# A change to a kernel

A Trainium2 kernel in raw Bass. Each change is traced through the code before it is run; then its result is given, and at the end why.

## The inputs

From the reference program:

~~~python
kernel_name = 'mk_audio_tower_d1_tok_audfeat512_r4_846b75'
~~~

The reference program's inputs, by name, type and shape:

~~~text
x: float32 [64, 125, 32]
L0_tok_W: float32 [128, 512]
L0_tok_b: float32 [128]
L0_attn_Wq: float32 [128, 128]
L0_attn_bq: float32 [128]
L0_attn_Wk: float32 [128, 128]
L0_attn_bk: float32 [128]
L0_attn_Wv: float32 [128, 128]
L0_attn_bv: float32 [128]
L0_attn_Wo: float32 [128, 128]
L0_attn_bo: float32 [128]
L0_attn_gamma: float32 [128]
L0_attn_beta: float32 [128]
L0_ffn_rc_w1: float32 [128, 128, 3]
L0_ffn_rc_b1: float32 [128]
L0_ffn_rc_w2: float32 [10, 128, 3]
L0_ffn_rc_b2: float32 [10]
L0_ffn_sh_w1: float32 [512, 128, 9]
L0_ffn_sh_b1: float32 [512]
L0_ffn_sh_w2: float32 [128, 512, 1]
L0_ffn_sh_b2: float32 [128]
L0_ffn_e_w1: float32 [10, 128, 512]
L0_ffn_e_b1: float32 [10, 512]
L0_ffn_e_w2: float32 [10, 512, 128]
L0_ffn_e_b2: float32 [10, 128]
L0_ffn_ln_g: float32 [128]
L0_ffn_ln_b: float32 [128]
~~~

## The kernel

This version passes the check below. Parts that the changes do not touch are left out, as marked.

~~~python
from contextlib import ExitStack
import numpy as np
import concourse.bass as bass
from concourse import mybir
F32 = mybir.dt.float32
F32R = mybir.dt.float32r
BF16 = mybir.dt.bfloat16
I32 = mybir.dt.int32
U32 = mybir.dt.uint32
ALU = mybir.AluOpType
ACT = mybir.ActivationFunctionType
AX = mybir.AxisListType
P = 128
B, LX, FEATS = 64, 125, 32
STRIDE, PATCH = 8, 16
T = 1 + (LX - PATCH) // STRIDE
N = B * T
NT = N // P
D = 128
# ... lines 20 to 24 left out
E, DHID = 10, 512
HC = DHID // P
KSH, KRC = 9, 3
HALVES = [(0, 512), (512, N)]
# ... lines 29 to 43 left out
TILES = [range(0, 4), range(4, NT)]
# ... lines 45 to 49 left out
TILE_RANGE = [slice(0, 4), slice(4, NT)]
# ... lines 51 to 55 left out
XW, X_ID, X_GATE = D + 2, D, D + 1
R_TOK, R_GAMMA, R_RC2, R_LNG, R_LNB, R_IOTA, R_PLACE = range(7)
R_N = 7
IOTA_E, IOTA_P, IOTA_B, IOTA_T = 0, 16, 32, 64
FAR = 100.0
NEG = -3.0e38
TOP = 2
# ... lines 63 to 68 left out
HW = N // 2
FHALVES = [(0, HW), (HW, N)]
WB = 2 * DHID + HC
W2, B1 = DHID, 2 * DHID
NB = (TOP * N + E * (P - 1)) // P
NR = 8
LOADS = [(0, 2), (2, 6), (6, 14), (14, NB)]
EARLY = 4
X_BANK, Y_BANK = 4, 5
# ... lines 78 to 83 stand in the diff
M_ORDER = (1, 2, 0, 3)
M_BANK = [{1: 0, 2: 1, 0: 2, 3: 3}, {1: 4, 2: 6, 0: 7, 3: 5}]
GATE_BANK = 4
PAIRS = {1: (0, NP), 0: (1, NP), 2: (0, NP - 1)}
def conv_pieces(taps, half):
    lo, hi = FHALVES[half]
    mid = taps // 2
    out = []
    for tap in [mid] + [k for k in range(taps) if k != mid]:
        d = (tap - mid) * B
        a, b = max(lo, -d), min(hi, N - d)
# ... lines 95 to 97 left out
def build(nc, xT, wtok, wqkvo, wrc1, wrc2, wsh1, wsh2, wexp, b2sh, cols, rows, brow, ident, upper, spare_ids, out):
    with ExitStack() as ctx:
        def sb(name, shape, dt=F32, scope=ctx):
            return scope.enter_context(nc.sbuf_tensor(name, shape, dt))
        sems = {}
        def S(name):
            if name not in sems:
                sems[name] = ctx.enter_context(nc.semaphore(name))
            return sems[name]
# ... lines 107 to 123 left out
        rows_s = sb("rows_s", [P, R_N, D])
        ident_s = sb("ident_s", [P, P])
# ... lines 126 to 128 left out
        b2sh_s = sb("b2sh_s", [NT * (E + 1), N])
        zero_s = sb("zero_s", [P, D])
        spare_id = sb("spare_id", [P, NB, XW - D])
        tsh = raw[:, 0:HC * N].rearrange("p (c n) -> p c n", c=HC)
# ... lines 133 to 135 left out
        c1 = [raw[:, a:a + HW] for a in ((T + 4 + NDSF) * B, HC * N)]
        h = sb("h", [P, NT, D])
        x1 = sb("x1", [P, NT, D])
        hbeta = sb("hbeta", [P, NT, D])
        xnT = sb("xnT", [P, N])
        cT = sb("cT", [P, N])
        gatesT = cT[0:NT * (E + 1), 0:P]
        on, h2, zt = x1, h, xnT[:].rearrange("p (i d) -> p i d", d=D)
        spare = xT_s[:].rearrange("p a j b -> p (a j b)")
        x3e = spare[:, 0:TOP * NT * XW].rearrange("p (k i d) -> p k i d", k=TOP, d=XW)
        x3 = x3e[:, 0, :, 0:D]
# ... lines 147 to 150 left out
        rstd = sb("rstd", [P, 4, NT])
# ... lines 152 to 168 left out
        ctx_s = sb("ctx_s", [P, N], F32, att)
# ... lines 170 to 176 left out
        tb = sb("tb", [P, NTT, HC, P])
        yb = sb("yb", [P, NY, D])
        xb = sb("xb", [P, NB, XW])
        xid = sb("xid", [P, NB], I32)
        xTb = sb("xTb", [P, 2, P])
        eb = wu12[:].rearrange("p u g n -> p (u g n)")[:, 0:NEB * HC * P].rearrange("p (j c n) -> p j c n", j=NEB, c=HC)
        xh = sb("xh", [P, N], F32R)
        xl = sb("xl", [P, N], F32R)
        gel_s = sb("gel_s", [P, 2])
# ... lines 186 to 193 stand in the diff
        top8 = sb("top8", [P, NT, 8])
        top8_e = sb("top8_e", [P, NT, 8], U32)
        pick = sb("pick", [P, TOP, NT, E])
        both = sb("both", [P, NT + 1, E], BF16)
        over = sb("over", [P, E, NT])
        nblk = sb("nblk", [P, E + 1])
        bends = sb("bends", [P, E + 1])
        bst, bend = bends[:, 0:E], bends[:, 1:E + 1]
        place = sb("place", [P, NT, E])
        placed = sb("placed", [P, TOP, NT, E])
        slot = sb("slot", [P, TOP * NT], I32)
        past = sb("past", [1, NB, E])
# ... lines 206 to 213 stand in the diff
        gates = sb("gates", [P, NT, E + 1])
        xs_dram = nc.dram_tensor("xs_rows", (NB * P, XW), F32, kind="Internal").ap()
        ys_dram = nc.dram_tensor("ys_rows", ((TOP * N + NB * P), D), F32, kind="Internal").ap()
        psum = ctx.enter_context(nc.psum_tensor("psum", [P, 8, 512], F32))
        ps = [psum[:, i, :] for i in range(8)]
        block = ctx.enter_context(nc.Block())
        def halves(ap):
            return ap.rearrange("p (h n) -> p h n", h=2)
# ... lines 222 to 225 left out
        def tiles3(ap, n):
            return ap[:, 0:n * D].rearrange("p (i d) -> p i d", d=D)
# ... lines 228 to 231 left out
        h_t, x1_t, x3_t, on_t, h2_t, z_t, zt_t = (tile_list(t) for t in (h, x1, x3, on, h2, z, zt))
        o_ps = bank_tiles((0, 1), O_TILES)
        h2_ps = bank_tiles(H2_BANKS, LN_GROUPS)
        z_ps = bank_tiles(Z_BANKS, TILES)
        def y_ps(j):
            return ps[U_BANKS[NB % NU] if j == NB - 2 else Y_BANK][:, 0:D]
        by_tap = ps[4][:, 2 * (KRC + 1) * E:(NT + 2) * (KRC + 1) * E].rearrange("p (i k e) -> p i k e", k=KRC + 1, e=E)
        def ln_tiles(n, k):
            return (GROUPS, LN_GROUPS, LN_GROUPS, TILES)[n][k]
# ... lines 241 to 266 left out
        def product_qk(engine, h):
            q_ap = qt[:, h, :].rearrange("p (r e) -> p r e", e=DH) if h in POOL_QK else qkv(0, h)
            if h in E_OUTER:
                k_ap = kt[:, h, :].rearrange("p (e o s) -> p e o s", o=1, s=T).broadcast_to([P, DH, T, T])
                q_ap = q_ap.rearrange("p r (e o) -> p e r o", o=1).broadcast_to([P, DH, T, T])
                o_ap = prod[:, h, :].rearrange("p (e r s) -> p e r s", r=T, s=T)
            else:
                k_ap = kt[:, h, :].rearrange("p (o s e) -> p o s e", o=1, e=DH).broadcast_to([P, T, T, DH])
                q_ap = q_ap.rearrange("p r (o e) -> p r o e", o=1).broadcast_to([P, T, T, DH])
                o_ap = prod[:, h, :].rearrange("p (r s e) -> p r s e", s=T, e=DH)
            return engine.tensor_tensor(o_ap, q_ap, k_ap, ALU.mult)
        def product_pv(engine, h):
            if h in S_INNER:
                e_ap = weight(h).rearrange("p r (o s) -> p r o s", o=1).broadcast_to([P, T, DH, T])
                v_ap = vt[:, h, :].rearrange("p (o e s) -> p o e s", o=1, s=T).broadcast_to([P, T, DH, T])
                o_ap = pv[:, h, :].rearrange("p (r e s) -> p r e s", e=DH, s=T)
            else:
                e_ap = weight(h).rearrange("p r (s o) -> p s r o", o=1).broadcast_to([P, T, T, DH])
                v_ap = vt[:, h, :].rearrange("p (s o e) -> p s o e", o=1, e=DH).broadcast_to([P, T, T, DH])
                o_ap = pv[:, h, :].rearrange("p (s r e) -> p s r e", r=T, e=DH)
            return engine.tensor_tensor(o_ap, e_ap, v_ap, ALU.mult)
        def fetch(engine, queue, hf, k):
            a, b = TILES[hf][0], TILES[hf][-1] + 1
            engine.dma_start(yg[:, k, a:b, :], ys_dram[k * N:(k + 1) * N, :].rearrange("(p i) d -> p i d", i=NT)[:, a:b, :])\
                .then_inc(S(f"yg_{queue}{hf}"), 16)
        def store(engine, hf, k):
            a, b = TILES[hf][0], TILES[hf][-1] + 1
            engine.dma_start(out[:, HT * k + a:HT * k + b, :], z[k * B:(k + 1) * B, a:b, :]).then_inc(S("stored"), 16)
        @block.sync
        def _(sp):
            for k, tiles in enumerate(X_PARTS):
                a = X_PARTS[k - 1] + 1 if k else 0
                b = tiles + 1
                sp.dma_start(xT_s[:, :, a:b], xT[:, :, a:b]).then_inc(S(f"ld_x{k}"), 16)
            sp.dma_start(wqkvo_s[:], wqkvo).then_inc(S("ld_qkvo"), 16)
            sp.dma_start(rows_s[:, R_TOK + 1:, :], rows[:, R_TOK + 1:, :]).then_inc(S("ld_cst"), 16)
            for dst, src in ((cols_s, cols), (upper_s, upper)):
                sp.dma_start(dst[:], src).then_inc(S("ld_cst"), 16)
            sp.dma_start(wu12[:, 0], wsh1[:, 1]).then_inc(S("ld_mid"), 16)
            for k in range(2):
                sp.dma_start(raw02[:, k], wsh1[:, 2 * k]).then_inc(S("ld_outer"), 16)
            sp.dma_start(wsh2_s[:], wsh2).then_inc(S("ld_sh2"), 16)
            sp.dma_start(wrc1_s[:], wrc1).then_inc(S("ld_rc"), 16)
            sp.dma_start(wrc2_s[:], wrc2).then_inc(S("ld_rc"), 16)
            sp.dma_start(spare_id[:], spare_ids).then_inc(S("ld_spare"), 16)
            sp.wait_ge(S("pool_cst"), 4)
            xs_fill = xs_dram.rearrange("(j p) d -> p j d", p=P)
            sp.dma_start(xs_fill[:, :, 0:D], zero_s[:].rearrange("p (o d) -> p o d", o=1).broadcast_to([P, NB, D])).then_inc(S("xs_zero"), 16)
            ys_fill = ys_dram[0:TOP * N, :].rearrange("(j p) d -> p j d", p=P)
            sp.dma_start(ys_fill, zero_s[:].rearrange("p (o d) -> p o d", o=1).broadcast_to([P, TOP * NT, D])).then_inc(S("ys_zero"), 16)
            sp.wait_ge(S("ld_spare"), 16)
            sp.dma_start(xs_fill[:, :, D:XW], spare_id[:]).then_inc(S("xs_zero"), 16)
            def load_weights(j):
                if j >= NR:
                    sp.wait_ge(S("down_mm"), j - NR + 1)
                e = sp.value_load(own[0:1, j:j + 1], min_val=0, max_val=E - 1)
                sp.dma_start(wring[:, j % NR, :], wexp[bass.ds(e, 1), :, :].rearrange("e p n -> p (e n)")).then_inc(S(f"ld_w{j % NR}"), 16)
            sp.wait_ge(S("own_done"), 1)
            for j in range(EARLY):
                load_weights(j)
            sp.dma_start(b2sh_s[:], b2sh).then_inc(S("ld_b2"), 16)
            sp.wait_ge(S("scattered"), 16 * TOP * NT)
            for k, (a, b) in enumerate(LOADS):
                sp.dma_start(xb[:, a:b, :], xs_dram[a * P:b * P, :].rearrange("(j p) d -> p j d", p=P)).then_inc(S(f"ld_xb{k}"), 16)
            sp.wait_ge(S("m3_mm"), HC)
            for j in range(EARLY, NR):
                load_weights(j)
# ... lines 334 to 340 stand in the diff
                sp.wait_ge(S(f"out_done{hf}"), len(TILES[hf]))
                store(sp, hf, 0)
            sp.wait_ge(S("stored"), 16 * 4)
        @block.gpsimd
        def _(pool):
            pool.memset(ones_b[:], 1.0).then_inc(S("pool_cst"), 1)
            pool.memset(ones_f[:], 1.0).then_inc(S("pool_cst"), 1)
            pool.memset(brow_hl[:].bitcast(F32), 0.0).then_inc(S("brow_zero"), 1)
            pool.memset(mhalf[:], -0.5).then_inc(S("pool_cst"), 1)
            pool.memset(zero_s[:], 0.0).then_inc(S("pool_cst"), 1)
            pool.wait_ge(S("pool_cst"), 4)
            def inv_std(n, k):
                pool.wait_ge(S("var_done"), ln_count(n, k))
                sl = tile_range(n, k)
                pool.tensor_tensor(rstd[:, n, sl], veps[:, n, sl], mhalf[:, sl], ALU.pow).then_inc(S("rstd_done"), 1)
            pool.wait_ge(S("brow_hi"), 1)
            low_row = slice(ROW_LO, ROW_LO + 1)
            pool.tensor_tensor(brow_hl[low_row], brow_s[low_row], brow_hl[low_row], ALU.subtract).then_inc(S("brow_lo"), 1)
            pool.wait_ge(S("brow_lo"), 1)
            for k in range(len(GROUPS)):
                inv_std(0, k)
                if k != 1:
                    sl = tile_range(0, k)
                    pool.tensor_scalar(minus_mean[:, sl], mv[:, 0, sl, 0], -1.0, None, ALU.mult).then_inc(S("mean_done"), 1)
                    pool.wait_ge(S("mean_done"), (k + 2) // 2)
                    pool.wait_ge(S("rstd_done"), k + 1)
                    pool.tensor_tensor(nmr[:, 0, sl], minus_mean[:, sl], rstd[:, 0, sl], ALU.mult).then_inc(S("nmr0_done"), 1)
            for n, hd in enumerate(POOL_QK):
# ... lines 369 to 371 left out
            def add_weights(k):
                pool.dma_start(wu12[:], raw02[:, k:k + 1].broadcast_to([P, 2, 3, DHID]), accum_op=ALU.add).then_inc(S("wu_sum"), 16)
# ... lines 374 to 386 left out
            pool.tensor_copy(x3e[:, :, :, X_ID], cols_s[:, C_ID:C_ID + TOP * NT].rearrange("p (k i) -> p k i", k=TOP))\
                .then_inc(S("id_done"), 1)
            pool.wait_ge(S("rch_done"), 1)
            pool.tensor_tensor(wrc1_l[:], wrc1_s[:], wrc1_h[:], ALU.subtract).then_inc(S("rc_split"), 1)
            pool.wait_ge(S("wu_h_done"), 2)
            pool.tensor_tensor(wu03_l[:, 0], raw02[:, 0], wu_h[:, 0], ALU.subtract).then_inc(S("wu_l_pool"), 1)
            outer = [t.rearrange("p g n -> p (g n)") for t in (wu03_l[:, 1], raw02[:, 1], wu_h[:, 3])]
            for k in range(3):
                part = slice(k * DHID, (k + 1) * DHID)
                pool.tensor_tensor(*(t[:, part] for t in outer), ALU.subtract).then_inc(S("wu_l_pool"), 1)
# ... lines 397 to 401 left out
            pool.tensor_tensor(wu12_l[:, 0], wu12[:, 0], wu_h[:, 1], ALU.subtract).then_inc(S("wu1_l"), 1)
            pool.wait_ge(S("xs_zero"), 32)
            pool.wait_ge(S("id_done"), 1)
            pool.wait_ge(S("x3_copied"), 1)
            pool.wait_ge(S("gk_done"), 2)
            for n in range(TOP * NT):
                pool.wait_ge(S("slot_done"), n // NT + 1)
                pool.indirect_dma_start(xs_dram, bass.IndirectOffsetOnAxis(ap=slot[:, n:n + 1], axis=0), x3e[:, n // NT, n % NT, :], None)\
                    .then_inc(S("scattered"), 16)
            for k, (a, b) in enumerate(LOADS):
                pool.wait_ge(S(f"ld_xb{k}"), 16)
                pool.tensor_copy(xid[:, a:b], xb[:, a:b, X_ID]).then_inc(S("xid_done"), 1)
# ... lines 414 to 423 stand in the diff
                    sl = slice(tiles[0], tiles[-1] + 1)
                    pool.tensor_tensor(rstd[:, 3, sl], veps[:, 3, sl], mhalf[:, sl], ALU.pow).then_inc(S(f"rstd3_{k}"), 1)
        @block.tensor
        def _(pe):
            mm = nc.tensor.matmul
            def keep_going(n, bank):
                for _ in range(n):
                    mm(ps[bank], ones_b[:], ones_b[:].rearrange("p (o d) -> p o d", o=1).broadcast_to([P, 4, P]), start=True, stop=True)
            def tokenise(i):
                for k, tiles in enumerate(X_PARTS):
                    if i == (X_PARTS[k - 1] if k else 0):
                        pe.wait_ge(S(f"ld_x{k}"), 16)
                g = [k for k, tiles in enumerate(GROUPS) if i in tiles][0]
                col = (i - GROUPS[g][0]) * D
                for k in range(KP):
                    a = i + k // 2
                    ins = mm(ps[g][:, col:col + D], xT_s[:, k % 2, a], wtok_s[:, k, :], start=(k == 0), stop=(k == KP - 1))
                if i == GROUPS[g][-1]:
                    ins.then_inc(S("tok_mm"), 1)
            def x3_transposes(k):
                for n, i in enumerate(LN_GROUPS[k]):
# ... lines 445 to 449 left out
                    ins = nc.tensor.transpose(ps[X3_BANKS[k]][:, col:col + P], x3[:, i, :], ident_s[:])
                ins.then_inc(S("x3T_mm"), 1)
            def bias_row(n, o_ap, tiles, start):
                mm(o_ap, ones_r[:], brow_hl[:, n:n + 1, :].broadcast_to([P, len(tiles), D]), start=start, stop=False)
            def project(n, bank, col, tiles):
                for i in tiles:
                    a = col + (i - tiles[0]) * D
                    ins = mm(ps[bank][:, a:a + D], xnT[:, i * P:(i + 1) * P], wqkvo_s[:, n, :], start=False, stop=(i == tiles[-1]))
# ... lines 458 to 466 left out
            def normalised(g):
# ... lines 468 to 471 left out
                for i in GROUPS[g]:
                    col = (i - GROUPS[g][0]) * P
                    ins = nc.tensor.transpose(ps[XT_BANK[g]][:, col:col + P], x1[:, i, :], ident_s[:])
# ... lines 475 to 511 left out
            def sum_outer(o_ap, src, n):
                w = DH * SS // n
                for k in range(n):
                    ins = mm(o_ap, ident_s[:], src[:, k * w:(k + 1) * w], start=(k == 0), stop=(k == n - 1))
# ... lines 516 to 531 left out
            def residual(bank, src, tiles):
                mm(ps[bank][:, 0:len(tiles) * D], ident_s[:], src[:, tiles[0]:tiles[-1] + 1, :], start=True, stop=False)
            pe.wait_ge(S("sub_done"), 3)
            pe.wait_ge(S("inv_done"), 4)
            def context_transposes(k):
                for i in O_TILES[k]:
                    pe.wait_ge(S("ctx_done"), (H * (i + 1) - 1) // T + 1)
                    col = (i - O_TILES[k][0]) * P
                    ins = nc.tensor.transpose(ps[2 + k][:, col:col + P], ctx_s[:, i * P:(i + 1) * P], ident_s[:])
# ... lines 541 to 554 left out
            for bank, tiles in zip(H2_BANKS, LN_GROUPS):
                residual(bank, h, tiles)
                bias_row(4, ps[bank][:, 0:len(tiles) * D], tiles, False)
                for i in tiles:
                    pe.wait_ge(S("scaled_mean"), i + 1)
                    pe.wait_ge(S("diag_done"), i + 1)
                    mm(h2_ps[i], xnT[:, i * P:(i + 1) * P], on[:, i, :], start=False, stop=(i == tiles[-1])).then_inc(S("h2_mm"), 1)
# ... lines 562 to 578 left out
            def product(c, m, part, last):
                w = wu_h[:, m] if part < 2 else (wu03_l[:, m // 3] if m in (0, 3) else wu12_l[:, m - 1])
                x = dsf_l if part == 1 else dsf_h
                for g, (qa, qb) in PAIRS.items():
                    a = M_START[m] + 3 * g - 2 + 2 * qa
                    ins = mm(ps[M_BANK[c % 2][m]][:, qa * B:qb * B], w[:, g, c * P:(c + 1) * P], x[:, a:a + 2 * (qb - qa) - 1:2, :],
                             start=(part == 0 and g == 1), stop=(last and g == 2))
                if last:
                    ins.then_inc(S(f"m{m}_mm"), 1)
            def block_x(j):
                for k, (a, _) in enumerate(LOADS):
# ... lines 590 to 596 left out
                nc.tensor.transpose(ps[X_BANK][:, col:col + P], xb[:, j, 0:D], ident_s[:]).then_inc(S("xTb_mm"), 1)
            def block_up(j):
# ... lines 599 to 606 left out
                for c in range(HC):
                    ins = mm(ps[U_BANKS[j % NU]][:, c * P:(c + 1) * P], wring[:, j % NR, c * P:(c + 1) * P], xTb[:, j % 2, :],
                             start=True, stop=True)
                ins.then_inc(S("block_mm"), 1)
            def block_down(j):
# ... lines 612 to 614 left out
                elif j == NB - 2:
                    pe.wait_ge(S("tb_done"), NB - NU)
                else:
                    pe.wait_ge(S("yb_done"), j)
                for c in range(HC):
                    ins = mm(y_ps(j), tb[:, j % NTT, c, :], wring[:, j % NR, W2 + c * P:W2 + (c + 1) * P],
                             start=(c == 0), stop=(c == HC - 1))
                ins.then_inc(S("down_mm"), 1)
            def gate_transpose():
                pe.wait_ge(S("gates_done"), 1)
                pe.wait_ge(S("c1_done"), 2)
                nc.tensor.transpose(ps[GATE_BANK][0:NT * (E + 1), 0:P], gates[:].rearrange("p i e -> p (i e)"), ident_s[:])\
# ... lines 627 to 630 left out
            for hf in range(2):
                if hf == 1:
                    pe.wait_ge(S("h2_done"), 1)
# ... lines 634 to 652 left out
            for i in range(NT + 2):
                a = (i * (KRC + 1) + KRC - 1) * E
                taps = ps[4][:, a:a + KRC * KRC * E].rearrange("p (t x) -> p t x", x=KRC * E)[:, :, 0:E]
                ins = mm(taps, rT9[:, i].rearrange("p h b -> p (h b)"), wrc2_s[:], start=True, stop=True)
# ... lines 657 to 668 left out
            mm(counts, upper_b[:], both[:].rearrange("p i e -> p (i e)"), start=True, stop=False)
            for n in range(1, NT + 1):
                ins = mm(counts[:, n * E:], ones_b[:], both[:, 0:NT + 1 - n, :].rearrange("p i e -> p (i e)"), start=False, stop=(n == NT))
# ... lines 672 to 689 left out
            for c in range(2, HC):
                for m, done in zip(M_ORDER, ("c1_done", "uv_done", "y0_done", "y1_done")):
                    pe.wait_ge(S(done), c - 1)
                    if c == 3 and m == 1:
                        pe.wait_ge(S("gT_done"), 1)
                    for part in range(3):
                        product(c, m, part, part == 2)
                    if c == 2 and m == 2:
                        gate_transpose()
            def second_bias(hf):
                lo, hi = HALVES[hf]
                mm(ps[Z_BANKS[hf]][:, 0:hi - lo], gatesT, b2sh_s[:, lo:hi], start=False, stop=False)
            def shared_down(hf, c, opens=False):
# ... lines 703 to 714 stand in the diff
            residual(Z_BANKS[0], x3, TILES[0])
            block_x(0)
            block_x(1)
            shared_down(1, 0, True)
            block_up(0)
            for step in range(2, NB + 3):
                if step < NB:
                    block_x(step)
                if step <= NB:
                    block_up(step - 1)
                if step == 3:
                    shared_down(0, 0)
                if step == NB + 2:
                    second_bias(0)
                if step >= 3:
                    block_down(step - 3)
            second_bias(1)
# ... lines 732 to 751 stand in the diff
            A = nc.scalar.activation
            act.dma_start(wtok_s[:], wtok).then_inc(S("ld_tok"), 16)
            act.dma_start(rows_s[:, R_TOK:R_TOK + 1, :], rows[:, R_TOK:R_TOK + 1, :]).then_inc(S("ld_rowtok"), 16)
            act.dma_start(brow_s[:], brow).then_inc(S("ld_brow"), 16)
            act.dma_start(ident_s[:], ident).then_inc(S("ld_ident"), 16)
            act.wait_ge(S("pool_cst"), 2)
            A(ones_r[:], ones_f[:], ACT.Copy).then_inc(S("ones_done"), 1)
            act.wait_ge(S("ld_brow"), 16)
            act.wait_ge(S("brow_zero"), 1)
            A(brow_hl[0:ROW_LO + 1], brow_s[:], ACT.Copy).then_inc(S("brow_hi"), 1)
            def normalise_rows(g):
                act.wait_ge(S("nmr0_done"), (g + 2) // 2)
                for i in GROUPS[g]:
                    A(x1_t[i], h_t[i], ACT.Identity, bias=nmr[:, 0, i:i + 1], scale=rstd[:, 0, i:i + 1]).then_inc(S("x1_act"), 1)
            def copy_rows(g):
                act.wait_ge(S("x1T_mm"), g + 1)
                lo, hi = GROUPS[g][0] * P, (GROUPS[g][-1] + 1) * P
                A(xnT[:, lo:hi], ps[XT_BANK[g]][:, 0:hi - lo], ACT.Copy).then_inc(S("x1T_done"), 1)
            def spread(dst, n, h, flip):
                o_ap = dst[:, h, :].rearrange("p (e s) -> p s e", s=T) if flip else dst[:, h, :].rearrange("p (s e) -> p s e", e=DH)
                return A(o_ap, qkv(n, h), ACT.Copy)
# ... lines 773 to 794 left out
            A(wu12[:, 1], wu12[:, 0], ACT.Copy, scale=-1.0).then_inc(S("mid_neg"), 1)
            keys(2)
            keys(3)
            def context_rows(k):
                act.wait_ge(S("cT_mm"), k + 1)
                lo, hi = O_TILES[k][0] * P, (O_TILES[k][-1] + 1) * P
                A(cT[:, lo:hi], ps[2 + k][:, 0:hi - lo], ACT.Copy).then_inc(S("cT_done"), 1)
            def exps(hd):
                act.wait_ge(S("sub_done"), hd + 1)
                A(weight(hd), sd[:, hd, :].rearrange("p (r s) -> p r s", s=T), ACT.Exp, scale=float(DH) ** -0.5)\
# ... lines 805 to 807 left out
            A(hcol[:], cols_s[:, C_SH1:C_SH1 + HC], ACT.Copy, scale=0.5).then_inc(S("hcol_done"), 1)
            A(upper_b[:], upper_s[:], ACT.Copy).then_inc(S("upper_done"), 1)
            act.wait_ge(S("ld_outer"), 32)
            for k, m in enumerate((0, 3)):
                A(wu_h[:, m], raw02[:, k], ACT.Copy).then_inc(S("wu_h_done"), 1)
# ... lines 813 to 817 left out
            A(wrc1_h[:], wrc1_s[:], ACT.Copy).then_inc(S("rch_done"), 1)
            context_rows(0)
            act.wait_ge(S("wu_sum"), 32)
            A(wu_h[:, 1], wu12[:, 0], ACT.Copy).then_inc(S("wu_h_done"), 1)
            context_rows(1)
            act.wait_ge(S("pool_cst"), 4)
            A(rT9[:, 0, 0, :], zero_s[:, 0:B], ACT.Copy).then_inc(S("zeroed"), 1)
            A(rT9[:, NT + 1, 1, :], zero_s[:, 0:B], ACT.Copy).then_inc(S("zeroed"), 1)
            A(both[:, NT, :], zero_s[:, 0:E], ACT.Copy).then_inc(S("zeroed"), 1)
            act.wait_ge(S("wu_l_pool"), 1)
            for a in (0, T + 2):
                A(xp[:, a:a + 2], zero_s[:].rearrange("p (t b) -> p t b", b=B), ACT.Copy).then_inc(S("xp_zero"), 1)
            for k, tiles in enumerate(LN_GROUPS):
                act.wait_ge(S("rstd_done"), ln_count(1, k))
                for i in tiles:
                    A(xnT[:, i * P:(i + 1) * P], ident_s[:], ACT.Copy, scale=rstd[:, 1, i:i + 1])\
                        .then_inc(S("diag_done"), 1)
            A(wu_h[:, 2], wu12[:, 1], ACT.Copy).then_inc(S("wu_h_done"), 1)
            act.wait_ge(S("nmr_done"), 1)
            for i in LN_GROUPS[0]:
                A(x3_t[i], h2_ps[i], ACT.Identity, bias=nmr[:, 2, i:i + 1], scale=rstd[:, 2, i:i + 1]).then_inc(S("x3_act"), 1)
            for k in range(len(LN_GROUPS)):
                act.wait_ge(S("x3T_mm"), k + 1)
                A(by_tile(xh[:])[:, tile_range(2, k)], tile_columns(k), ACT.Copy).then_inc(S("xh_done"), 1)
            for k in range(len(LN_GROUPS)):
                act.wait_ge(S("xl_done"), k + 1)
                A(xp[:, 2:T + 2].rearrange("p (h i) b -> p i h b", h=2)[:, tile_range(2, k)], tile_columns(k), ACT.Copy)\
                    .then_inc(S("xp_done"), 1)
            A(gel_s[:, 0:1], cols_s[:, C_RC1:C_RC1 + 1], ACT.Gelu).then_inc(S("gelu_table"), 1)
            def high_part(n):
                act.wait_ge(S("dsf_form"), n + 1)
                sl = dsf_range(M_ORDER[n])
                A(dsf_h[:, sl], dsf[:, sl], ACT.Copy).then_inc(S("dsf_h"), 1)
            def gelu(o_ap, i_ap):
                A(o_ap, i_ap, ACT.Gelu, bias=cols_s[:, C_RC1:C_RC1 + 1]).then_inc(S("gelu_done"), 1)
            act.wait_ge(S("h2_done"), len(LN_GROUPS))
            A(by_tap[:, :, KRC, :], rows_s[:, R_RC2:R_RC2 + 1, 0:E].broadcast_to([P, NT, E]), ACT.Copy).then_inc(S("bias_set"), 1)
# ... lines 855 to 864 left out
            A(x3e[:, 1, :, 0:D], x3, ACT.Copy).then_inc(S("x3_copied"), 1)
            def first_sum(c):
# ... lines 867 to 871 left out
                A(c1[c % 2], sums(c, 1), ACT.Identity, bias=hcol[:, c:c + 1], scale=0.25).then_inc(S("c1_done"), 1)
            def tanh(c):
# ... lines 874 to 876 left out
                A(ex[c % 2], rr[c % 2], ACT.Tanh).then_inc(S("a2_done"), 1)
            def gates_in_rows():
                act.wait_ge(S("gT_mm"), 1)
                A(gatesT, ps[GATE_BANK][0:NT * (E + 1), 0:P], ACT.Copy).then_inc(S("gT_done"), 1)
            A(gel_s[:, 1:2], cols_s[:, C_ZERO:C_ZERO + 1], ACT.Exp).then_inc(S("exp_table"), 1)
            first_sum(0)
            act.wait_ge(S("dm_done"), 1)
            A(ed[:], dm[:], ACT.Tanh, scale=0.5).then_inc(S("ed_done"), 1)
            act.wait_ge(S("ed_done"), 1)
            for k, sign in enumerate((-0.5, 0.5)):
                A(gk[:, k, :], ed[:], ACT.Identity, bias=cols_s[:, C_HALF:C_HALF + 1], scale=sign).then_inc(S("gk_done"), 1)
# ... lines 888 to 894 left out
            def blocks_x():
                act.wait_ge(S("xTb_mm"), 2)
                A(xTb[:].rearrange("p j n -> p (j n)"), ps[X_BANK][:, 0:2 * P], ACT.Copy).then_inc(S("xTb_done"), 1)
            def block_exp(j):
# ... lines 899 to 902 left out
                for c in range(HC):
                    ins = A(eb[:, j % NEB, c, :], ps[U_BANKS[j % NU]][:, c * P:(c + 1) * P], ACT.Exp,
# ... lines 905 to 907 left out
            def block_out(j):
                act.wait_ge(S("down_mm"), j + 1)
                if j >= NY:
                    act.wait_ge(S(f"ys_out{j % NY}"), 16 * (j // NY))
                A(yb[:, j % NY, :], y_ps(j), ACT.Copy, scale=xb[:, j, X_GATE:X_GATE + 1]).then_inc(S("yb_done"), 1)
            tanh(3)
            blocks_x()
            block_exp(0)
            for step in range(1, NB + 2):
                if step < NB:
                    block_exp(step)
# ... lines 919 to 933 stand in the diff
            for hf in (1, 0):
                act.wait_ge(S(f"out_done{hf}"), len(TILES[hf]))
                store(act, hf, 1)
        @block.vector
        def _(dve):
            V = nc.vector
            chain = [0]
            def link(ins):
                chain[0] += 1
                ins.then_inc(S("dve_chain"), 1)
                dve.wait_ge(S("dve_chain"), chain[0])
            def bc(row):
                return rows_s[:, row:row + 1, :]
            def ln_stats(n, src, hf):
                for i in ln_tiles(n, hf):
                    ins = V.bn_stats(stats[:, n, i, :], src[i])
                link(ins)
                for i in ln_tiles(n, hf):
                    ins = V.bn_aggr(mv[:, n, i, :], stats[:, n, i, :])
                link(ins)
                sl = tile_range(n, hf)
                if n in (1, 2):
                    ins = V.tensor_tensor(veps[:, n, sl], ps[EPS_BANK][:, EPS_COL:][:, sl], mv[:, n, sl, 1], ALU.add)
                else:
                    ins = V.tensor_scalar(veps[:, n, sl], mv[:, n, sl, 1], EPS, None, ALU.add)
                ins.then_inc(S("var_done"), 1)
            def normalise(k):
                dve.wait_ge(S("rstd_done"), ln_count(2, k))
                for i in LN_GROUPS[k]:
                    V.tensor_scalar(x3_t[i], h2_ps[i], mv[:, 2, i, 0:1], rstd[:, 2, i:i + 1], ALU.subtract, ALU.mult)\
                        .then_inc(S("x3_done"), 1)
            def scaled_less_mean(k):
                for i in LN_GROUPS[k]:
                    V.scalar_tensor_tensor(on_t[i], o_ps[i], mv[:, 1, i, 0:1], rows_s[:, R_GAMMA, :], ALU.subtract, ALU.mult)\
                        .then_inc(S("scaled_mean"), 1)
            def keep_rows(k):
                return V.tensor_copy(h2[:, tile_range(2, k), :], tiles3(ps[H2_BANKS[k]], len(LN_GROUPS[k])))
            dve.wait_ge(S("ld_rowtok"), 16)
            for g, tiles in enumerate(GROUPS):
                if g == 2:
                    dve.wait_ge(S("rstd_done"), 2)
                    for i in GROUPS[1]:
                        V.tensor_scalar(x1_t[i], h_t[i], mv[:, 0, i, 0:1], rstd[:, 0, i:i + 1], ALU.subtract, ALU.mult)\
# ... lines 977 to 979 left out
                ins = V.tensor_tensor(h[:, i0:i0 + n, :], tiles3(ps[g], n), bc(R_TOK).broadcast_to([P, n, D]), ALU.add)
                ins.then_inc(S("h_done"), 1)
                dve.wait_ge(S("h_done"), g + 1)
                ln_stats(0, h_t, g)
            def softmax_in(h):
                s_ap = score(h).rearrange("p (r s) -> p r s", s=T)
                link(V.tensor_reduce(smx[:, h, :], s_ap, AX.X, ALU.max))
                V.tensor_tensor(sd[:, h, :].rearrange("p (r s) -> p r s", s=T), s_ap,
                                smx[:, h, :].rearrange("p (r o) -> p r o", o=1).broadcast_to([P, T, T]),
                                ALU.subtract).then_inc(S("sub_done"), 1)
            def denominator(h):
                dve.wait_ge(S("exp_done"), h + 1)
                link(V.tensor_reduce(sden[:, h, :], weight(h), AX.X, ALU.add))
                V.reciprocal(sden[:, h, :], sden[:, h, :]).then_inc(S("inv_done"), 1)
            def context(h):
                dve.wait_ge(S("inv_done"), h + 1)
                V.tensor_tensor(head(ctx_s[:], h), context_sum(h).rearrange("p (r e) -> p r e", e=DH),
                                sden[:, h, :].rearrange("p (r o) -> p r o", o=1).broadcast_to([P, T, DH]),
                                ALU.mult).then_inc(S("ctx_done"), 1)
            def sum_inner(h):
                dve.wait_ge(S(f"pv{h}"), 1)
                V.tensor_reduce(context_sum(h).rearrange("p (r e) -> p r e", e=DH),
                                pv[:, h, :].rearrange("p (r e s) -> p r e s", e=DH, s=T), AX.X, ALU.add)\
                    .then_inc(S(f"o_sum{h}"), 1)
            def score_inner(h):
                dve.wait_ge(S(f"prod{h}"), 1)
                link(V.tensor_reduce(score(h).rearrange("p (r s) -> p r s", s=T),
                                     prod[:, h, :].rearrange("p (r s e) -> p r s e", s=T, e=DH), AX.X, ALU.add))
# ... lines 1008 to 1038 left out
            link(V.memset(ps[EPS_BANK][:, EPS_COL:EPS_COL + NT], EPS))
            dve.wait_ge(S("o_mm"), 1)
            ln_stats(1, o_ps, 0)
            scaled_less_mean(0)
            dve.wait_ge(S("o_mm"), 2)
            for k in (1, 2):
                ln_stats(1, o_ps, k)
            for k in (1, 2):
                scaled_less_mean(k)
            for k, tiles in enumerate(LN_GROUPS):
                dve.wait_ge(S("h2_mm"), tiles[-1] + 1)
                ln_stats(2, h2_ps, k)
                if k == 1:
                    dve.wait_ge(S("rstd_done"), ln_count(2, 0))
                    sl = tile_range(2, 0)
                    V.scalar_tensor_tensor(nmr[:, 2, sl], mv[:, 2, sl, 0], -1.0, rstd[:, 2, sl], ALU.mult, ALU.mult).then_inc(S("nmr_done"), 1)
            for k in (1, 2):
                normalise(k)
            for k in range(len(LN_GROUPS)):
                dve.wait_ge(S("xh_done"), k + 1)
                sl = tile_range(2, k)
                V.tensor_tensor(by_tile(xl[:])[:, sl], tile_columns(k), by_tile(xh[:])[:, sl], ALU.subtract).then_inc(S("xl_done"), 1)
            for n, k in enumerate((2, 0, 1)):
                keep_rows(k).then_inc(S("h2_done"), 1)
            def form(n):
                a, b, c = ((1, 2, ALU.add), (2, 1, ALU.subtract), (0, 2, ALU.subtract))[n]
                sl = dsf_range(M_ORDER[n])
                w = sl.stop - sl.start
                V.tensor_tensor(dsf[:, sl], xp[:, a:a + w], xp[:, b:b + w], c).then_inc(S("dsf_form"), 1)
            def low_part(n):
                dve.wait_ge(S("dsf_h"), n + 1)
                sl = dsf_range(M_ORDER[n])
                V.scalar_tensor_tensor(dsf_l[:, sl], dsf[:, sl], 1.0, dsf_h[:, sl], ALU.mult, ALU.subtract).then_inc(S("dsf_l"), 1)
# ... lines 1072 to 1079 left out
            iota = rows_s[:, R_IOTA, :]
            def over_e(ap):
                return ap.rearrange("p (i o) -> p i o", o=1).broadcast_to([P, NT, E])
            link(V.memset(nblk[:, 0:1], 0.0))
            dve.wait_ge(S("L_mm"), 1)
            link(V.tensor_reduce(L[:], by_tap.rearrange("p i k e -> p i e k"), AX.X, ALU.add))
            for i in range(NT):
                ins = V.max(top8[:, i, :], L[:, i, :])
            link(ins)
            for i in range(NT):
                ins = V.max_index(top8_e[:, i, :], top8[:, i, :], L[:, i, :])
            link(ins)
            numbers = iota[:, IOTA_B:IOTA_B + E].rearrange("p (k i e) -> p k i e", k=1, i=1).broadcast_to([P, TOP, NT, E])
            chosen = top8_e[:, :, 0:TOP].rearrange("p i (k e) -> p k i e", e=1).broadcast_to([P, TOP, NT, E])
            link(V.tensor_tensor(pick[:], numbers, chosen, ALU.is_equal))
            V.tensor_tensor(both[:, 0:NT, :], pick[:, 0], pick[:, 1], ALU.add).then_inc(S("both_done"), 1)
            V.tensor_tensor(dm[:], top8[:, :, 1], top8[:, :, 0], ALU.subtract).then_inc(S("dm_done"), 1)
# ... lines 1097 to 1099 left out
            link(V.tensor_tensor(over[:], counts[:, NT, :].rearrange("p (e o) -> p e o", o=1).broadcast_to([P, E, NT]),
                                 iota[:, IOTA_P:IOTA_P + NT].rearrange("p (o k) -> p o k", o=1).broadcast_to([P, E, NT]), ALU.is_gt))
            link(V.tensor_reduce(nblk[:, 1:E + 1], over[:], AX.X, ALU.add))
            link(V.tensor_tensor_scan(bends[:], nblk[:], zero_s[:, 0:E + 1], 0.0, ALU.add, ALU.add))
            link(V.scalar_tensor_tensor(place[:], bst.rearrange("p (o e) -> p o e", o=1).broadcast_to([P, NT, E]), float(P),
                                        counts[:, 0:NT, :], ALU.mult, ALU.add))
            for k in range(TOP):
                link(V.tensor_tensor(placed[:, k], pick[:, k], place[:], ALU.mult))
                with nc.allow_low_precision(reason="whole numbers"):
                    V.tensor_reduce(slot[:, k * NT:(k + 1) * NT], placed[:, k], AX.X, ALU.add).then_inc(S("slot_done"), 1)
            low_part(2)
            dve.wait_ge(S("wu_h_done"), 4)
            V.scalar_tensor_tensor(wu12_l[:, 1], wu12[:, 1], 1.0, wu_h[:, 2], ALU.mult, ALU.subtract).then_inc(S("wu2_l"), 1)
            link(V.tensor_tensor(past[:], bend[0:1, :].rearrange("p (o e) -> p o e", o=1).broadcast_to([1, NB, E]),
                                 iota[0:1, IOTA_B:IOTA_B + NB].rearrange("p (j o) -> p j o", o=1).broadcast_to([1, NB, E]), ALU.is_le))
            link(V.tensor_reduce(own_f[:], past[:], AX.X, ALU.add))
            V.tensor_scalar(own[:], own_f[:], float(E - 1), None, ALU.min).then_inc(S("own_done"), 1)
            def shared_sums(c):
# ... lines 1118 to 1120 left out
                V.scalar_tensor_tensor(even, sums(c, 2), 0.25, c1[c % 2], ALU.mult, ALU.add)
                V.scalar_tensor_tensor(odd, sums(c, 2), -0.25, c1[c % 2], ALU.mult, ALU.add).then_inc(S("uv_done"), 1)
                dve.wait_ge(S("uv_done"), c + 1)
                dve.wait_ge(S("m0_mm"), c + 1)
                V.scalar_tensor_tensor(even, sums(c, 0), 0.5, even, ALU.mult, ALU.add).then_inc(S("y0_done"), 1)
                dve.wait_ge(S("m3_mm"), c + 1)
                V.scalar_tensor_tensor(odd, sums(c, 3), -0.5, odd, ALU.mult, ALU.add).then_inc(S("y1_done"), 1)
            def shared(c):
# ... lines 1129 to 1131 left out
                for k in range(2):
                    for hf in range(2):
# ... lines 1134 to 1136 left out
                        ins = V.scalar_tensor_tensor(t_ap[:, i::2, hf, :], e_ap[:, k, q:q + n], 1.0, r_ap[:, k, q:q + n],
                                                     ALU.add, ALU.mult)
# ... lines 1139 to 1142 left out
            for k in range(TOP):
                link(V.tensor_tensor(gsum[:, k], pick[:, k], over_e(gk[:, k, :]), ALU.mult))
            link(V.memset(gates[:, :, E:E + 1], 1.0))
            V.tensor_tensor(gates[:, :, 0:E], gsum[:, 0], gsum[:, 1], ALU.add).then_inc(S("gates_done"), 1)
# ... lines 1147 to 1157 left out
            def block_elu(j):
                if j >= NTT:
                    dve.wait_ge(S("down_mm"), j - NTT + 1)
                part = HC // 2 if j == 0 else HC
                for lo in range(0, HC, part):
                    dve.wait_ge(S("eb_done"), 2 * j + (lo + part) * 2 // HC)
                    e_ap = eb[:, j % NEB, lo:lo + part, :]
                    link(V.tensor_scalar(e_ap, e_ap, 1.0, 1.0, ALU.min, ALU.subtract))
                for c in range(HC):
                    ins = V.scalar_tensor_tensor(tb[:, j % NTT, c, :], ps[U_BANKS[j % NU]][:, c * P:(c + 1) * P],
                                                 wring[:, j % NR, B1 + c:B1 + c + 1], eb[:, j % NEB, c, :], ALU.add, ALU.max)
                ins.then_inc(S("tb_done"), 1)
            for step in range(2, NB + 2):
# ... lines 1171 to 1192 stand in the diff
                    V.scalar_tensor_tensor(x1_t[i], src[i], mv[:, 3, i, 0:1], rows_s[:, R_LNG, :], ALU.subtract, ALU.mult)\
                        .then_inc(S("scaled_mean"), 1)
            def results():
                dve.wait_ge(S("scaled_mean"), 2 * NT)
                dve.wait_ge(S("h2_done"), len(LN_GROUPS) + 1)
                for k, tiles in enumerate(R_PARTS[0]):
                    dve.wait_ge(S("rstd3_0"), k + 1)
                    for i in tiles:
# ... lines 1201 to 1209 stand in the diff
def shape_numbers():
    row = np.zeros(D, np.float32)
    row[IOTA_E:IOTA_E + E] = np.arange(E) - FAR
    row[IOTA_P:IOTA_P + NT] = np.arange(NT) * P
    row[IOTA_B:IOTA_B + NB] = np.arange(NB)
    row[IOTA_T:IOTA_T + NT] = np.arange(NT)
    return row
def place_numbers():
    return (np.array([k * N + i for k in range(TOP) for i in range(NT)])[None] + NT * np.arange(P)[:, None]).astype(np.float32)
def by_tile_diagonal(rows):
# ... lines 1220 to 1222 left out
    return out.reshape(NT * len(rows), N)
def spare_numbers():
    ids = TOP * N + np.arange(NB)[None] * P + np.arange(P)[:, None]
    return np.stack([ids, np.zeros_like(ids)], axis=2).astype(np.float32)
def kernel(**inputs):
# ... lines 1228 to 1248 left out
    laid = {
# ... lines 1250 to 1259 left out
        "rows": _np.broadcast_to(rowv[None], (P, R_N, D)),
# ... lines 1261 to 1274 left out
~~~

## The check

Each version is built for the chip and then run in the instruction-level simulator with its race detector on. The run must end, and the outputs must be finite and agree with the reference within bounds. A version can fail by a data race, a semaphore race, a deadlock, NaN or inf, wrong values, a read of memory that it has not written, or a refusal by the build. The simulator fills memory that was never written with NaN and refuses most reads of bytes that still belong to an earlier tile.

## Change 1, to the kernel above

~~~diff
--- before.py
+++ after.py
@@ -78,6 +78,7 @@
 U_BANKS = (0, 1, 6, 7)
 Z_BANKS = (2, 3)
 NU, NEB, NTT, NY = 4, 4, 3, 4
+LAST = (NB - 2, NB - 1)
 NP = T // 2
 SUM, DIFF, NDSF = T + 2, 2 * T + 3, 3 * T + 4
 M_START = {0: 0, 1: SUM, 2: DIFF, 3: 1}
@@ -186,8 +187,8 @@
         yg = wring[:].rearrange("p j n -> p (j n)")[:, 0:TOP * N].rearrange("p (k i d) -> p k i d", k=TOP, d=D)
         rT9 = sb("rT9", [P, NT + 2, 2, B])
         ex1 = sb("ex1", [P, N])
-        hot = sb("hot", [P, NT, P], F32R)
-        y_last = sb("y_last", [P, 2, D], F32R)
+        hot = sb("hot", [P, len(LAST), NT, P], F32R)
+        y_last = sb("y_last", [P, len(LAST), 2, D], F32R)
         rr = [hbeta[:].rearrange("p i d -> p (i d)"), xnT[:]]
         ex = [x1[:].rearrange("p i d -> p (i d)"), ex1[:]]
         L = sb("L", [P, NT, E])
@@ -206,8 +207,8 @@
         own_f = sb("own_f", [1, NB])
         own = sb("own", [1, NB], I32)
         dm = sb("dm", [P, NT])
-        tok = sb("tok", [P, 2])
-        tok_t = sb("tok_t", [P, NT])
+        tok = sb("tok", [P, 2, len(LAST)])
+        tok_t = sb("tok_t", [P, len(LAST), NT])
         ed = sb("ed", [P, NT])
         gk = x3e[:, :, :, X_GATE]
         gsum = sb("gsum", [P, TOP, NT, E])
@@ -334,7 +335,7 @@
             for j in range(NR, NB):
                 load_weights(j)
             for k in range(NY):
-                sp.wait_ge(S(f"ys_out{k}"), 16 * ((NB - 2 - k) // NY + 1))
+                sp.wait_ge(S(f"ys_out{k}"), 16 * ((LAST[0] - 1 - k) // NY + 1))
             for hf in (1, 0):
                 fetch(sp, "sp", hf, 0)
             for hf in (1, 0):
@@ -414,10 +415,11 @@
                 pool.wait_ge(S("xid_done"), k + 1)
                 if k == 0:
                     pool.wait_ge(S("ys_zero"), 16)
-                for j in range(a, min(b, NB - 1)):
+                for j in range(a, min(b, LAST[0])):
                     pool.wait_ge(S("yb_done"), j + 1)
                     pool.indirect_dma_start(ys_dram, bass.IndirectOffsetOnAxis(ap=xid[:, j:j + 1], axis=0), yb[:, j % NY, :], None)\
                         .then_inc(S(f"ys_out{j % NY}"), 16)
+            pool.tensor_tensor(h2[:], h2[:], rows_s[:, R_LNB:R_LNB + 1, :].broadcast_to([P, NT, D]), ALU.add).then_inc(S("h2_done"), 1)
             for done, k in enumerate((1, 0)):
                 pool.wait_ge(S("var_done"), 3 * len(GROUPS) + done + 1)
                 for tiles in R_PARTS[k]:
@@ -703,12 +705,16 @@
                 pe.wait_ge(S("tsh_done"), c + 1)
                 for i in TILES[hf]:
                     mm(z_ps[i], tsh[:, c, i * P:(i + 1) * P], wsh2_s[:, c, :], start=(opens and i == TILES[hf][0]), stop=False)
-            def last_block(hf):
-                for i in TILES[hf]:
-                    mm(z_ps[i], hot[:, i, :], y_last[:, 0, :], start=False, stop=False)
-                    ins = mm(z_ps[i], hot[:, i, :], y_last[:, 1, :], start=False, stop=(hf == 1 and i == TILES[hf][-1]))
-                if hf == 1:
-                    ins.then_inc(S("z_mm"), 1)
+            def last_blocks(hf):
+                for n, j in enumerate(LAST):
+                    pe.wait_ge(S("hot_done"), n + 1)
+                    pe.wait_ge(S("y_high"), n + 1)
+                    pe.wait_ge(S("y_low"), n + 1)
+                    for i in TILES[hf]:
+                        for part in range(2):
+                            ins = mm(z_ps[i], hot[:, n, i, :], y_last[:, n, part, :], start=False,
+                                     stop=(j == LAST[-1] and i == TILES[hf][-1] and part == 1))
+                ins.then_inc(S("z_mm"), 1)
             pe.wait_ge(S("y1_done"), HC - 1)
             pe.wait_ge(S("ld_sh2"), 16)
             pe.wait_ge(S("ld_b2"), 16)
@@ -732,20 +738,14 @@
             for hf in (1, 0):
                 for c in range(1, HC):
                     shared_down(hf, c)
-                pe.wait_ge(S("hot_done"), 1)
-                pe.wait_ge(S("y_last"), 2)
-                last_block(hf)
-            for k, queue in enumerate(("sp", "act")):
-                pe.wait_ge(S(f"yg_{queue}0"), 16)
-                ins = mm(ps[Z_BANKS[0]][:, 0:len(TILES[0]) * D], ident_s[:], yg[:, k, TILE_RANGE[0], :], start=False, stop=(k == TOP - 1))
-            ins.then_inc(S("z_mm"), 1)
+                last_blocks(hf)
             r_ps = ps[U_BANKS[0]]
             pe.wait_ge(S("h2_done"), len(LN_GROUPS) + 1)
             residual(U_BANKS[0], h2, TILES[1])
             for n, i in enumerate(TILES[1]):
                 pe.wait_ge(S("scaled_mean"), NT + n + 1)
                 pe.wait_ge(S("diag_done"), NT + n + 1)
-                ins = mm(r_ps[:, n * D:(n + 1) * D], xnT[:, n * P:(n + 1) * P], x1[:, i, :], start=False, stop=(i == TILES[1][-1]))
+                ins = mm(r_ps[:, n * D:(n + 1) * D], ex1[:, n * P:(n + 1) * P], x1[:, i, :], start=False, stop=(i == TILES[1][-1]))
             ins.then_inc(S("h2_mm"), 1)
         @block.scalar
         def _(act):
@@ -919,15 +919,16 @@
                 if step >= 2:
                     block_out(step - 2)
             act.wait_ge(S("yb_done"), NB)
-            A(y_last[:, 0], yb[:, (NB - 1) % NY, :], ACT.Copy).then_inc(S("y_last"), 1)
+            for n, j in enumerate(LAST):
+                A(y_last[:, n, 0], yb[:, j % NY, :], ACT.Copy).then_inc(S("y_high"), 1)
             for k in range(NY):
-                act.wait_ge(S(f"ys_out{k}"), 16 * ((NB - 2 - k) // NY + 1))
+                act.wait_ge(S(f"ys_out{k}"), 16 * ((LAST[0] - 1 - k) // NY + 1))
             for hf in (1, 0):
                 fetch(act, "act", hf, 1)
             act.wait_ge(S("rstd3_1"), 1)
             act.wait_ge(S("z_mm"), 1)
             for n, i in enumerate(TILES[1]):
-                A(xnT[:, n * P:(n + 1) * P], ident_s[:], ACT.Copy, scale=rstd[:, 3, i:i + 1])\
+                A(ex1[:, n * P:(n + 1) * P], ident_s[:], ACT.Copy, scale=rstd[:, 3, i:i + 1])\
                     .then_inc(S("diag_done"), 1)
             act.wait_ge(S("h2_mm"), NT + 1)
             A(z[:, TILE_RANGE[1], :], tiles3(ps[U_BANKS[0]], len(TILES[1])), ACT.Copy).then_inc(S("out_done1"), len(TILES[1]))
@@ -1171,22 +1172,30 @@
                 if step < NB:
                     block_x(step)
                 block_elu(step - 2)
-            last_id = xb[:, NB - 1, X_ID:X_ID + 1]
-            link(V.tensor_scalar(tok[:, 0:1], last_id, float(N), float(N), ALU.is_ge, ALU.mult))
-            link(V.tensor_tensor(tok[:, 1:2], last_id, tok[:, 0:1], ALU.subtract))
-            link(V.tensor_tensor(tok_t[:], tok[:, 1:2].broadcast_to([P, NT]), iota[:, IOTA_T:IOTA_T + NT], ALU.subtract))
-            V.scalar_tensor_tensor(hot[:], tok_t[:].rearrange("p (i o) -> p i o", o=1).broadcast_to([P, NT, P]), 1.0,
-                                   rows_s[:, R_PLACE:R_PLACE + 1, :].broadcast_to([P, NT, P]), ALU.mult, ALU.is_equal).then_inc(S("hot_done"), 1)
-            V.scalar_tensor_tensor(h2[:], h2[:], 1.0, bc(R_LNB).broadcast_to([P, NT, D]), ALU.mult, ALU.add).then_inc(S("h2_done"), 1)
-            dve.wait_ge(S("y_last"), 1)
-            V.scalar_tensor_tensor(y_last[:, 1], yb[:, (NB - 1) % NY, :], 1.0, y_last[:, 0], ALU.mult, ALU.subtract).then_inc(S("y_last"), 1)
+            last_ids = xb[:, LAST[0]:LAST[-1] + 1, X_ID]
+            link(V.tensor_scalar(tok[:, 0], last_ids, float(N), float(N), ALU.is_ge, ALU.mult))
+            link(V.tensor_tensor(tok[:, 1], last_ids, tok[:, 0], ALU.subtract))
+            link(V.tensor_tensor(tok_t[:], tok[:, 1].rearrange("p (n o) -> p n o", o=1).broadcast_to([P, len(LAST), NT]),
+                                 iota[:, IOTA_T:IOTA_T + NT].rearrange("p (o i) -> p o i", o=1).broadcast_to([P, len(LAST), NT]), ALU.subtract))
+            for n, j in enumerate(LAST):
+                V.scalar_tensor_tensor(hot[:, n], tok_t[:, n].rearrange("p (i o) -> p i o", o=1).broadcast_to([P, NT, P]), 1.0,
+                                       rows_s[:, R_PLACE:R_PLACE + 1, :].broadcast_to([P, NT, P]), ALU.mult, ALU.is_equal).then_inc(S("hot_done"), 1)
+                dve.wait_ge(S("y_high"), n + 1)
+                V.scalar_tensor_tensor(y_last[:, n, 1], yb[:, j % NY, :], 1.0, y_last[:, n, 0], ALU.mult, ALU.subtract).then_inc(S("y_low"), 1)
+            def fetched(hf):
+                sl = TILE_RANGE[hf]
+                dve.wait_ge(S(f"yg_sp{hf}"), 16)
+                dve.wait_ge(S(f"yg_act{hf}"), 16)
+                link(V.scalar_tensor_tensor(zt[:, sl, :], yg[:, 0, sl, :], 1.0, yg[:, 1, sl, :], ALU.mult, ALU.add))
+            def joined(hf):
+                sl = TILE_RANGE[hf]
+                dve.wait_ge(S("z_mm"), 2 - hf)
+                link(V.tensor_tensor(zt[:, sl, :], tiles3(ps[Z_BANKS[hf]], len(TILES[hf])), zt[:, sl, :], ALU.add))
+            fetched(1)
             sl = TILE_RANGE[1]
-            dve.wait_ge(S("z_mm"), 1)
-            link(V.tensor_tensor(zt[:, sl, :], tiles3(ps[Z_BANKS[1]], len(TILES[1])), x3[:, sl, :], ALU.add))
-            dve.wait_ge(S("yg_sp1"), 16)
-            link(V.tensor_tensor(zt[:, sl, :], zt[:, sl, :], yg[:, 0, sl, :], ALU.add))
-            dve.wait_ge(S("yg_act1"), 16)
-            link(V.tensor_tensor(zt[:, sl, :], zt[:, sl, :], yg[:, 1, sl, :], ALU.add))
+            link(V.scalar_tensor_tensor(zt[:, sl, :], zt[:, sl, :], 1.0, x3[:, sl, :], ALU.mult, ALU.add))
+            fetched(0)
+            joined(1)
             ln_stats(3, zt_t, 1)
             def less_mean(hf, src):
                 for i in TILES[hf]:
@@ -1201,9 +1210,9 @@
                         V.scalar_tensor_tensor(z_t[i], x1_t[i], rstd[:, 3, i:i + 1], h2_t[i], ALU.mult, ALU.add)\
                             .then_inc(S("out_done0"), 1)
             less_mean(1, zt_t)
-            dve.wait_ge(S("z_mm"), 2)
-            ln_stats(3, z_ps, 0)
-            less_mean(0, z_ps)
+            joined(0)
+            ln_stats(3, zt_t, 0)
+            less_mean(0, zt_t)
             results()
 def shape_constants():
     return np.eye(P, dtype=np.float32), np.triu(np.ones((P, P), np.float32), 1)
~~~

### Trace

1. Hunks in order.
 - `LAST = (NB - 2, NB - 1)`: NB = (1792 + 1270)//128 = 23, so LAST = (21, 22).
 - `hot`, `y_last`, `tok`, `tok_t` each gain a dimension of 2.
 - sp: the `ys_out{k}` targets change.
 - Pool: scatters stop at block 20, and an in-place add on `h2` is added with an `h2_done` increment.
 - PE: `last_blocks` covers two blocks; semaphores `hot_done`, `y_high`, `y_low`, `z_mm`.
 - PE: the identity matmuls over `yg` are removed; the final diagonal comes from `ex1`.
 - Act: two `y_high` copies, new `ys_out` targets, diagonals written to `ex1`.
 - DVE: two one-hots, two low parts, `fetched` and `joined`; `zt` now holds all seven tiles.
 - DVE tail: `ln_stats(3, zt_t, 0)` and `less_mean(0, zt_t)` read `zt`, not PSUM.

2. Scatter counts. Pool runs `for j in range(a, min(b, LAST[0]))` over LOADS ending (14, 23), so j runs 0..20. Slot 0 gets j = 0,4,..,20: six. Slots 1, 2, 3 get five each (last 17, 18, 19). The targets are (20-k)//4+1: k=0 gives 6, k=1 gives 5, k=2 gives 5, k=3 gives 17//4+1 = 5. They agree, so neither sp nor act stalls.

3. Can act overwrite a `yb` slot, or stall, at the end? `block_out(21)` waits `ys_out1` for 16*5: blocks 1, 5, 9, 13, 17, all scattered. `block_out(22)` waits `ys_out2` for 80: 2, 6, 10, 14, 18. Slots 1 and 2 then hold blocks 21 and 22, and nothing writes them later. `act.wait_ge(S("yb_done"), NB)` precedes the two `y_high` copies.

4. Does an earlier fetch damage weights in use? `yg` is `wring` elements 0..1791, while a slot is WB = 1028 long: slots 0 and 1, last used by blocks 16 and 17. A fetch now follows scatter 20, hence `yb_done` 21, hence `down_mm` 21, which is after both blocks' matmuls and their ELU reads. Blocks 21 and 22 may still be running, but in slots 5 and 6, from element 5140. There is no overlap.

5. Is `ys_dram` complete without blocks 21 and 22? Rows 0..1791 were zeroed (Pool waits `ys_zero` before scattering), so rows not scattered read as 0, and those tokens are owed by the one-hot path. No later scatter races the fetch.

6. One-hot values. `last_ids` is [P, 2], and `tok[:, 0]`, `tok[:, 1]` are [P, 2]. `tok_t` broadcasts [P,2,1] against [P,1,7]. Ids are k*896 + i + 7p, so subtracting 896 when id >= 896 leaves the token, and `hot[:, n]` compares token - i with `R_PLACE`. A spare id is at least 1792: token at least 896, minus 6 is 890, above 7*127 = 889, so it matches nothing if the place row is 7m (that line is left out, and unchanged). Every dependent step is under `link`. All operands are SBUF on one start partition.

7. `last_blocks`. For hf=1: n=0 waits `hot_done` 1, `y_high` 1, `y_low` 1; n=1 waits 2 of each. Each semaphore has one incrementing engine, in order: `y_high` only act, `y_low` and `hot_done` only DVE. DVE's loop is hot 0, wait `y_high` 1, low 0, hot 1, wait `y_high` 2, low 1. Nothing there waits for PE's tail, so no cycle. Per bank `stop` comes once, at block 22, last tile, part 1. The second call raises `z_mm` to 2. Both operands are F32R.

8. PSUM. `joined(1)` waits `z_mm` 1 and reads bank 3 while PE works on bank 2. `joined(0)` waits 2 and reads bank 2 while PE may write bank 0. The Trainium skill's PSUM page makes only a shared bank and quadrant collide; the banks differ.

9. Sums. Tiles 4..6: `zt` = yg0 + yg1, plus x3, plus bank 3. Tiles 0..3: yg0 + yg1 plus bank 2, which already holds `residual(Z_BANKS[0], x3, TILES[0])`. So x3 enters once in each half. The removed PE waits on `yg_*0` reappear in `fetched(0)`.

10. Does `fetched(0)` overwrite live data in `xnT` columns 0..511? Candidates: the old final diagonals, and `rr[1]`. Diagonals now go to `ex1`, and PE reads `ex1`. The `rr[1]` reader, `tanh(3)`, feeds `shared(3)`; the printed DVE tail contains no `shared`, so it ran earlier, though its wait is in a left-out line. Columns 512.. were overwritten by the same engine before the change under that ordering, and the tanh spans the whole buffer.

11. Is `ex1` free when act writes it? Act waits `z_mm` 1, after PE's `shared_down(1, 3)` waiting `tsh_done` 4, after DVE consumed `ex[1]` for c=3. Act's own tanh there is older. PE reads under `diag_done` NT+n+1. Closed.

12. The Pool add. Are DVE's `keep_rows` writes visible to Pool? Act waits `h2_done` 3 before `x3_copied`, and Pool waits `x3_copied`. `R_LNB` arrived with the other constant rows, which DVE reads before the `slot_done` that Pool waits on. GpSimd touches SBUF only. Older readers of `h` (PE's residual) precede `h2_mm`, hence those `keep_rows`.

13. Can the fourth `h2_done` increment satisfy an older wait? The first three come from DVE before `slot_done`, and Pool's comes after it. The waits for 1 and 3 lie upstream of `L_mm` and the slots, so only the waits for 4, on PE and DVE, meet Pool's increment. The readers are PE's `residual(U_BANKS[0], h2, ...)` and `results()`, both behind 4.

14. Did that wait also protect bank 0 from DVE's block 20 reads? It used to come from DVE's tail. PE now waits `y_low` 2 earlier, which DVE raises after `block_elu(22)`, so bank 0 stays ordered.

15. Ending. `fetched(0)` precedes `joined(1)`, so DVE needs all four fetches first; sp and act issue both halves before their next waits, act's `rstd3_1` included. Pool's add waits only on work already done, then it waits `var_done` 10 and 11, one from each `ln_stats(3, ...)`. No cycle. `less_mean(1)` follows linked statistics, and act's `z` write follows `h2_mm`, after all `yg` reads.

16. Space. Growth is 3584 + 1024 + 36 bytes per partition; the total cannot be formed from the printed lines.

17. Weighing: no fault found. The riskiest new access is the whole-width `zt` write over `xnT`, closed by moving the diagonals to `ex1` behind `act.wait_ge(S("z_mm"), 1)`. Residual doubt is SBUF space and left-out aliases. The forecast is a pass.

Verdict before the run: it passes the check (chance of passing: 86 in 100).

### Result

The version passed the check. It also gave the right result on a Trainium2 chip.

## Why change 1 passed

A near version failed with a data race:

~~~text
RaceCondition: Single-core race (core 0)
WRITE(xnT) without proper synchronization with prior op WRITE(xnT) which is DVE instruction #335, but this WRITE is only synchronized with DVE instructions through #331.
Prior Instruction I-2568 : DVE TensorTensor wait:S[z_mm]>=2 out=[dt.float32@xnT_set:[[896, 128], [1, 512]]] in=[dt.float32@psum_set+1024:[[4096, 128], [1, 512]], dt.float32@xnT_set:[[896, 128], [1, 512]]] op=AluOpType.add  update:S[dve_chain]++1
[cut]
~~~

From that version to this one:

~~~diff
--- before.py
+++ after.py
@@ -746,5 +746,5 @@
                 pe.wait_ge(S("scaled_mean"), NT + n + 1)
                 pe.wait_ge(S("diag_done"), NT + n + 1)
-                ins = mm(r_ps[:, n * D:(n + 1) * D], xnT[:, n * P:(n + 1) * P], x1[:, i, :], start=False, stop=(i == TILES[1][-1]))
+                ins = mm(r_ps[:, n * D:(n + 1) * D], ex1[:, n * P:(n + 1) * P], x1[:, i, :], start=False, stop=(i == TILES[1][-1]))
             ins.then_inc(S("h2_mm"), 1)
         @block.scalar
@@ -929,5 +929,5 @@
             act.wait_ge(S("z_mm"), 1)
             for n, i in enumerate(TILES[1]):
-                A(xnT[:, n * P:(n + 1) * P], ident_s[:], ACT.Copy, scale=rstd[:, 3, i:i + 1])\
+                A(ex1[:, n * P:(n + 1) * P], ident_s[:], ACT.Copy, scale=rstd[:, 3, i:i + 1])\
                     .then_inc(S("diag_done"), 1)
             act.wait_ge(S("h2_mm"), NT + 1)
~~~

The change could most easily have broken in the first columns of `xnT`. `zt` is a view of `xnT`, and tiles 0 to 3 now also pass through it: `fetched(0)` and then `joined(0)` write columns 0 to 511. In the near version act still wrote its diagonals to `xnT[:, n * P:(n + 1) * P]`, three tiles in columns 0 to 383, behind only `rstd3_1` and `z_mm` 1. The message fits that pair: the earlier write is the DVE TensorTensor that waits `z_mm` >= 2 and writes 512 columns of `xnT`, which is `joined(0)`. The later `xnT` write knows of DVE only through #331, not #335. The message cuts the later writer's name, but act's diagonal copy is the only `xnT` write that differs between the two versions, so it is the later writer.

This version writes `A(ex1[:, n * P:(n + 1) * P], ident_s[:], ...)`, and PE reads `ex1` in the last matmuls, so the two writers no longer share bytes. `ex1` is free by then: `z_mm` 1 follows `shared_down(1, c)` for every c, each behind `tsh_done` c + 1. The rule, that two engines' writes to the same bytes need proper synchronization between them, is the message's; the skill's overview also calls unsynced access to the same memory a real hazard.

The trace in hindsight. The forecast was right. Step 10 decided it, by asking whether the `zt` writes meet the final diagonals and closing with `ex1`; step 11 closed the reuse of `ex1`. Recounted: NB = 23, `ys_out` targets 6, 5, 5, 5, `yg` 1792 elements against slots of 1028, block 21 and 22 slots from 5140. These hold. Steps 10 and 11 rested partly on left-out lines (the `tanh` and `shared` waits), step 6 on the unprinted place row, and step 16 left the space sum open. The result settles the left-out waits for the simulator and shows that the space suffices, but does not by itself settle the place row; the right chip result adds that the values came out there.

To carry over. When a change widens the range of a shared buffer that one engine writes, list every other read and write of those columns, and check that each has its own buffer or is ordered with the new writes.
